# A change to a kernel

A Trainium2 kernel in raw Bass. Each change is traced through the code before it is run; then its result is given, and at the end why.

## The inputs

The reference program's inputs, by name, type and shape:

~~~text
L0_attn_x: float32 [1, 1024, 256]
L0_attn_w_qkv: float32 [256, 768]
L0_attn_w_out: float32 [256, 256]
L0_attn_decay_param: float32 [16]
L0_ffn_router_w: float32 [8, 256]
L0_ffn_w_gate_up: float32 [8, 256, 1024]
L0_ffn_w_down: float32 [8, 512, 256]
L0_ffn_shared_gate_up: float32 [256, 1024]
L0_ffn_shared_down: float32 [512, 256]
~~~

## The kernel

This version passes the check below. Parts that the changes do not touch are left out, as marked.

~~~python
from contextlib import ExitStack
import concourse.bass as bass
from concourse import mybir
ALU = mybir.AluOpType
ACT = mybir.ActivationFunctionType
AX = mybir.AxisListType
F32 = mybir.dt.float32
F32R = mybir.dt.float32r
BF16 = mybir.dt.bfloat16
I32 = mybir.dt.int32
P = 128
HEADS = 16
EPS_LN = 1e-5
EPS_DEN = 1e-6
SLOTS = 144
SQ = 32
NSQ = (SLOTS + SQ - 1) // SQ
WARM = 14
STRIP = 32
POOL_SCALED = 3
def build(nc, x, w_qkv, w_out, decay_param, router_w, w_gate_up, w_down, shared_gate_up, shared_down, out):
    _, T, D = x.shape
    E, _, F2 = w_gate_up.shape
    F = F2 // 2
    NT = T // P
    KC = D // P
    FC = F // P
    NH = T // 512
    TH = NT // NH
    HC = HEADS // KC
    HD = D // HEADS
    TILES = (T + E * (SLOTS - 1)) // SLOTS
    STEPS = (T - 1) // SLOTS
    ROWS = (TILES + 2) * SLOTS + NSQ * SQ
    x_rows = x.rearrange("a (i p) d -> p (a i) d", p=P)
    out_rows = out.rearrange("a (i p) d -> p (a i) d", p=P)
    sorted_rows = nc.dram_tensor("sorted_rows", (ROWS, D), F32, kind="Internal").ap()
    with ExitStack() as ctx:
        def sb(name, shape, dt):
            return ctx.enter_context(nc.sbuf_tensor(name, shape, dt))
        def sem(name):
            return ctx.enter_context(nc.semaphore(name))
        ident = sb("ident", [P, P], F32)
        before = sb("before", [P, P], BF16)
        ones = sb("ones", [P, P], BF16)
        nothing = sb("nothing", [P, P], BF16)
        eps = sb("eps", [P, 1], F32)
        root_eps = sb("root_eps", [P, 1], F32)
        head_of = sb("head_of", [P, P // HC, HC], F32)
        head_row = sb("head_row", [P, P], F32R)
# ... lines 51 to 54 left out
        em = sb("em", [P, E], F32)
        em_int = sb("em_int", [P, E], I32)
        steps_int = sb("steps_int", [P, E, STEPS + 1], I32)
        steps = sb("steps", [P, E, STEPS + 1], F32)
        restart = sb("restart", [P, E, NT], F32)
        ones8 = sb("ones8", [P, E], F32)
        ZK = 16
        ZW = ROWS * D // P // ZK
# ... lines 63 to 80 left out
        is_top = sb("is_top", [P, E, NT], F32)
        cand = sb("cand", [P, E, NT], F32)
        first = sb("first", [P, NT], F32)
        chosen = sb("chosen", [P, E, NT], BF16)
        upto = sb("upto", [P, E, NT], F32)
        pos = sb("pos", [P, E, NT], F32)
        over = sb("over", [P, E, STEPS + 1], F32)
        tiles_of = sb("tiles_of", [P, E], F32)
        tiles_upto = sb("tiles_upto", [P, E], F32)
        base = sb("base", [P, E], F32)
        slot = sb("slot", [P, NT], F32)
        slot_row = sb("slot_row", [P, NT], I32)
        plan = sb("plan", [1, E], I32)
        gexp = sb("gexp", [P, NT], F32)
        gone = sb("gone", [P, NT], F32)
        gate = sb("gate", [P, NT], F32)
        wqkv = sb("wqkv", [P, KC, 3 * D], F32)
        wqkv_hi = sb("wqkv_hi", [P, KC, 3 * D], F32R)
        wqkv_lo = sb("wqkv_lo", [P, KC, 3 * D], F32R)
        wout = sb("wout", [P, KC, D], F32)
        dec_h = sb("dec_h", [HEADS, 1], F32)
        dec_in = sb("dec_in", [HEADS, 1], F32)
        dec_e = sb("dec_e", [HEADS, 1], F32)
        dec_1 = sb("dec_1", [HEADS, 1], F32)
        decay = sb("decay", [P, KC], F32)
# ... lines 106 to 109 left out
        kvsum = sb("kvsum", [P, KC, T], F32)
        att_hi = sb("att_hi", [P, KC, T], F32R)
        att_lo = sb("att_lo", [P, KC, T], F32R)
        sgu = sb("sgu", [P, KC, F2], F32)
        sgu_hi = sb("sgu_hi", [P, KC, F2], F32R)
        sgu_lo = sb("sgu_lo", [P, KC, F2], F32R)
        sdn = sb("sdn", [P, FC, D], F32)
        hT_hi = [sb(f"hT_hi{n}", [P, FC, 512], F32R) for n in range(NH)]
        hT_lo = [sb(f"hT_lo{n}", [P, FC, 512], F32R) for n in range(NH)]
        gu = [sb(f"gu{p}", [P, KC, F2], F32) for p in range(2)]
        dn = [sb(f"dn{p}", [P, FC, D], F32) for p in range(2)]
        xgT = sb("xgT", [P, KC, NSQ * SQ], F32)
        yrow = sb("yrow", [P, NSQ, SQ * KC], F32)
        gu_of = [gu[0][:, :, :], gu[1][:, :, :], xT_raw[:, :, :]]
        dn_of = [dn[0][:, :, :], dn[1][:, :, :], ez[:, :, :].rearrange("p b t -> p (b t)").rearrange("p (f d) -> p f d", f=FC)]
        early = wqkv[:, :, :].rearrange("p c n -> p (c n)")
        xg = early[:, 0:NSQ * SQ * KC].rearrange("p (j f) -> p j f", j=NSQ)
        hr = early[:, 2 * D:2 * D + FC * SLOTS].rearrange("p (f s) -> p f s", f=FC)
        lrow = early[:, 0:512]
        second_hi = wqkv_hi[:, :, :].rearrange("p c n -> p (c n)")
        second_lo = wqkv_lo[:, :, :].rearrange("p c n -> p (c n)")
        sdn_hi = second_hi[:, 0:FC * D].rearrange("p (f d) -> p f d", f=FC)
        sdn_lo = second_lo[:, 0:FC * D].rearrange("p (f d) -> p f d", f=FC)
        wout_hi = second_hi[:, FC * D:(FC + KC) * D].rearrange("p (c d) -> p c d", c=KC)
        wout_lo = second_lo[:, FC * D:(FC + KC) * D].rearrange("p (c d) -> p c d", c=KC)
# ... lines 135 to 139 left out
        def silu_of(k):
            return (act_sb if k == LAST else silu_early)[:, k % 2, :]
        y_tok = q_sb[:, :, :].rearrange("p c (j d) -> p (c j) d", d=D)
        ps = ctx.enter_context(nc.psum_tensor("ps", [P, 8, 512], F32))
        LROW = 4
        ROUTE = 5
# ... lines 146 to 184 left out
        s_slot = sem("s_slot")
        s_plan = sem("s_plan")
        s_xs = sem("s_xs")
        s_xsp = sem("s_xsp")
# ... lines 189 to 224 left out
        s_ss = sem("s_ss")
        s_sh = sem("s_sh")
        s_shh = sem("s_shh")
        s_shl = sem("s_shl")
        s_xg0 = sem("s_xg0")
        s_xg = sem("s_xg")
        s_xgc = sem("s_xgc")
        s_gup = sem("s_gup")
        s_silu = sem("s_silu")
        s_hr = sem("s_hr")
        s_down = sem("s_down")
        s_yrow = sem("s_yrow")
        s_ystore = sem("s_ystore")
        s_lastrow = sem("s_lastrow")
        s_ylast_sp = sem("s_ylast_sp")
        s_ylast_act = sem("s_ylast_act")
        s_gather = [sem(f"s_gather{i}") for i in range(NT)]
        s_acc = sem("s_acc")
        s_sum = sem("s_sum")
        s_fin = sem("s_fin")
        s_out = sem("s_out")
        s_dve = sem("s_dve")
        block = ctx.enter_context(nc.Block())
        gu_dram = w_gate_up.rearrange("e (p c) n -> e p c n", c=KC)
        dn_dram = w_down.rearrange("e (c p) n -> e p c n", p=P)
        LAST = NH * FC - 1
        gate_bank = [5, 0, 2, 5, 0, 2, 4, 2]
        DEN = 6
        HROW = 6
# ... lines 254 to 257 left out
        GATE = (0, 2, 4)
        UP = (1, 3, 7)
        PARTS = ((0, 1), (2,), (3,))
        SILU_AT = ((0, 0), (1, 0), (1, SLOTS))
        bank_user = {3: 0, 4: 1, 5: 2, 6: 3}
        def three(o, w_hi, w_lo, m_hi, m_lo, start, stop):
            nc.tensor.matmul(o, w_hi, m_hi, start=start, stop=False)
            nc.tensor.matmul(o, w_hi, m_lo, start=False, stop=False)
            return nc.tensor.matmul(o, w_lo, m_hi, start=False, stop=stop)
        def silu_part(h):
            row, col = SILU_AT[h]
            return act_sb[:, row, col:col + len(PARTS[h]) * SLOTS]
        def row_store(eng, t, q, s_store):
            rows = sorted_rows[bass.ds(t * SLOTS, NSQ * SQ), q * SQ * KC:(q + 1) * SQ * KC]
            eng.dma_start(rows.rearrange("(j p) f -> p j f", p=SQ), yrow[q * SQ:(q + 1) * SQ, :, :]).then_inc(s_store, 16)
        @block.sync
        def _(sp):
            def x_load(n):
                two = slice(2 * n, 2 * n + 2)
                sp.dma_start(x_sb[:, two, :], x_rows[:, two, :]).then_inc(s_x[n - TH // 2], 16)
            def w_load(j, s_w):
                cols = slice(j * D, (j + 1) * D)
                sp.dma_start(wqkv[:, :, cols], w_qkv.rearrange("(c p) n -> p c n", p=P)[:, :, cols]).then_inc(s_w, 16)
            for i in range(0, TH, 2):
                sp.dma_start(x_sb[:, i, :], x_rows[:, i, :]).then_inc(s_xt[i], 16)
            w_load(1, s_wk)
            sp.wait_ge(s_xt[TH - 2], 16)
# ... lines 285 to 291 left out
            sp.wait_ge(s_const, 1)
            sp.dma_start(sorted_rows.rearrange("r d -> (r d)").rearrange("(p k w) -> p k w", p=P, k=ZK),
                         zeros[:, :].unsqueeze(1).broadcast_to([P, ZK, ZW])).then_inc(s_zero, 16)
            sp.dma_start(sdn[:, :, :], shared_down.rearrange("(c p) n -> p c n", p=P)).then_inc(s_sdn, 16)
            sp.dma_start(wout[:, :, :], w_out.rearrange("(c p) n -> p c n", p=P)).then_inc(s_wout, 16)
            def expert_load(e):
                sp.dma_start(gu_of[e][:, :, :], gu_dram[e]).then_inc(s_gu[e], 16)
                sp.dma_start(dn_of[e][:, :, :], dn_dram[e]).then_inc(s_dn[e], 16)
            for e in range(2):
                expert_load(e)
            ends = []
            def sorted_load(first, s_load):
                for q in range(P // SQ):
                    rows = sorted_rows[bass.ds(first, NSQ * SQ), q * SQ * KC:(q + 1) * SQ * KC]
                    sp.dma_start(xg[q * SQ:(q + 1) * SQ, :, :], rows.rearrange("(j p) f -> p j f", p=SQ)).then_inc(s_load, 16)
            def rows_of(e):
                ends.append(sp.value_load(plan[0:1, e:e + 1], min_val=e + 1, max_val=TILES))
                with sp.Fori(ends[e - 1] if e else 0, ends[e]) as t:
                    sp.wait_ge(s_yrow, t + 1)
                    for q in range(P // SQ):
                        row_store(sp, t, q, s_ystore)
                    sp.wait_ge(s_xgc, t + 2)
                    sorted_load(t * SLOTS + 3 * SLOTS, s_xg)
            def refill(e):
                p = e % 3
                rows_of(e)
                done = ends[e]
                sp.wait_ge(s_gup, 3 * done)
                sp.dma_start(gu_of[p][:, :, :], gu_dram[e + 3]).then_inc(s_gu[p], 16)
                sp.wait_ge(s_down, done)
                sp.dma_start(dn_of[p][:, :, :], dn_dram[e + 3]).then_inc(s_dn[p], 16)
            sp.wait_ge(s_scatter, 16 * NT)
            sp.wait_ge(s_wlk, 1)
            sp.wait_ge(s_wlv, 1)
            sp.wait_ge(s_wlq, 1)
            sorted_load(SLOTS, s_xg0)
            sp.wait_ge(s_lrow, 1)
            sp.wait_ge(s_q, 2 * NH)
            expert_load(2)
            sp.wait_ge(s_plan, 1)
            sp.wait_ge(s_xgc, 1)
            sorted_load(2 * SLOTS, s_xg)
            for e in range(E - 3):
                refill(e)
            for e in range(E - 3, E):
                rows_of(e)
            sp.wait_ge(s_xg, 64 * ends[7] + 64)
            sp.wait_ge(s_lastrow, 1)
            for q in range(2):
                row_store(sp, ends[7], q, s_ylast_sp)
            for i in range(1, NT, 2):
                sp.wait_ge(s_fin, i + 1)
                sp.dma_start(out_rows[:, i, :], x_sb[:, i, :]).then_inc(s_out, 16)
            sp.wait_ge(s_out, 16 * NT)
        @block.gpsimd
        def _(pool):
            pool.memset(eps[:, :], EPS_LN)
            pool.memset(zeros[:, :], 0.0).then_inc(s_const, 1)
            pool.memset(ident[:, :], 0.0).then_inc(s_const, 1)
            pool.memset(ones[:, :], 1.0).then_inc(s_const, 1)
            pool.memset(nothing[:, :], 0.0)
            pool.memset(head_of[:, :, :], 1.0).then_inc(s_const, 1)
# ... lines 354 to 356 left out
            pool.affine_select(out=ident[:, :], in_=ident[:, :], compare_op=ALU.not_equal, fill=1.0,
                               base=0, pattern=[[-1, P]], channel_multiplier=1).then_inc(s_const, 1)
            pool.affine_select(out=before[:, :], in_=nothing[:, :], compare_op=ALU.is_gt, fill=-1.0,
                               base=0, pattern=[[1, P]], channel_multiplier=-1).then_inc(s_const, 1)
            pool.affine_select(out=head_of[:, :, :], in_=head_of[:, :, :], compare_op=ALU.is_ge, fill=0.0,
                               base=0, pattern=[[0, P // HC], [-HD, HC]], channel_multiplier=1).then_inc(s_const, 1)
            pool.affine_select(out=spread[:, :, :], in_=spread[:, :, :], compare_op=ALU.is_ge, fill=0.0,
                               base=0, pattern=[[P, KC], [1, P]], channel_multiplier=-HD).then_inc(s_const, 1)
            pool.wait_ge(s_const, 9)
            pool.affine_select(out=head_of[:, :, :], in_=head_of[:, :, :], compare_op=ALU.is_ge, fill=0.0,
                               base=HD - 1, pattern=[[0, P // HC], [HD, HC]], channel_multiplier=-1).then_inc(s_const, 1)
            pool.affine_select(out=spread[:, :, :], in_=spread[:, :, :], compare_op=ALU.is_ge, fill=0.0,
                               base=HD - 1, pattern=[[-P, KC], [-1, P]], channel_multiplier=HD).then_inc(s_const, 1)
            pool.iota(em_int[:, :], pattern=[[1, E]], base=-E, channel_multiplier=0).then_inc(s_const, 1)
            pool.iota(steps_int[:, :, :], pattern=[[0, E], [SLOTS, STEPS + 1]], base=0,
                      channel_multiplier=0).then_inc(s_const, 1)
            pool.memset(restart[:, :, :], 1.0).then_inc(s_const, 1)
            pool.memset(ones8[:, :], 1.0).then_inc(s_const, 1)
            pool.memset(yrow[:, :, :], 0.0).then_inc(s_yrow, 1)
            pool.wait_ge(s_const, 15)
            pool.memset(restart[:, :, 0:1], 0.0).then_inc(s_const, 1)
            pool.tensor_copy(em[:, :], em_int[:, :]).then_inc(s_const, 1)
            pool.tensor_copy(steps[:, :, 1:], steps_int[:, :, 1:]).then_inc(s_const, 1)
            pool.memset(steps[:, :, 0:1], -1.0).then_inc(s_const, 1)
            pool.memset(low_row4[:, :], 1.0).then_inc(s_const, 1)
            pool.wait_ge(s_const, 20)
            pool.affine_select(out=low_row4[:, :], in_=low_row4[:, :], compare_op=ALU.is_ge, fill=0.0,
                               base=-HC, pattern=[[-STRIP, P // STRIP]], channel_multiplier=1).then_inc(s_const, 1)
            pool.wait_ge(s_const, 21)
            pool.affine_select(out=low_row4[:, :], in_=low_row4[:, :], compare_op=ALU.is_ge, fill=0.0,
                               base=2 * HC - 1, pattern=[[STRIP, P // STRIP]], channel_multiplier=-1).then_inc(s_const, 1)
            pool.wait_ge(s_whq, 1)
            pool.tensor_tensor(wqkv_lo[:, :, 0:D], wqkv[:, :, 0:D], wqkv_hi[:, :, 0:D].bitcast(F32), ALU.subtract).then_inc(s_wlq, 1)
            pool.wait_ge(s_xlo, KC + 1)
            pool.tensor_tensor(xT_raw[:, 0, 512:], xT_hi[:, 0, 512:].bitcast(F32), xT_lo[:, 0, 512:].bitcast(F32), ALU.add).then_inc(s_xraw_pool, 1)
            pool.wait_ge(s_xT, NH * KC)
            pool.wait_ge(s_slot, 1)
            for i in range(POOL_SCALED):
                pool.tensor_scalar(xn[:, i, :], xn[:, i, :], gate[:, i:i + 1], None, ALU.mult).then_inc(s_xsp, 1)
            pool.wait_ge(s_zero, 16)
            for i in range(NT):
                if i < POOL_SCALED:
                    pool.wait_ge(s_xsp, i + 1)
                else:
                    pool.wait_ge(s_xs, i + 1 - POOL_SCALED)
                pool.indirect_dma_start(sorted_rows, bass.IndirectOffsetOnAxis(ap=slot_row[:, i:i + 1], axis=0),
                                        xn[:, i, :], None).then_inc(s_scatter, 16)
            pool.wait_ge(s_qkv_sum, KC)
            pool.wait_ge(s_ylast_act, 32)
            pool.wait_ge(s_ylast_sp, 32)
            for i in range(NT):
                pool.indirect_dma_start(y_tok[:, i, :], None, sorted_rows,
                                        bass.IndirectOffsetOnAxis(ap=slot_row[:, i:i + 1], axis=0)).then_inc(s_gather[i], 16)
            for i in range(NT):
                pool.wait_ge(s_gather[i], 16)
        @block.scalar
        def _(act):
            A = nc.scalar.activation
            def norm(n):
                act.wait_ge(s_rstd, n + 1)
                for i in range(n * TH + 3, (n + 1) * TH):
                    A(xn[:, i, :], x_sb[:, i, :], ACT.Identity, scale=rstd[:, i:i + 1], bias=shift[:, i:i + 1]).then_inc(s_xna, 1)
            def x_hi(n):
                for c in range(KC):
                    act.wait_ge(s_xT, n * KC + c + 1)
                    A(xT_hi[:, c, n * 512:(n + 1) * 512], ps[:, 4 + c, :], ACT.Copy).then_inc(s_xhi, 1)
# ... lines 423 to 452 left out
            def scale_tokens(tiles):
                act.wait_ge(s_slot, 1)
                for i in tiles:
                    A(xn[:, i, :], xn[:, i, :], ACT.Identity, scale=gate[:, i:i + 1]).then_inc(s_xs, 1)
# ... lines 457 to 479 left out
            def hidden_hi(k):
                act.wait_ge(s_sh, k + 1)
                A(hT_hi[k // FC][:, k % FC, :], h_sb[:, k % 2, :], ACT.Copy).then_inc(s_shh, 1)
            def gate_silu(k):
                act.wait_ge(s_sg, 2 * k + 1)
                if k >= 2:
                    act.wait_ge(s_sh, k - 1)
                A(silu_of(k), ps[:, gate_bank[k], :], ACT.Silu).then_inc(s_ss, 1)
            act.wait_ge(s_plan, 1)
            for k in range(LAST):
                gate_silu(k)
                if k == 0:
                    total = act.value_load(plan[0:1, E - 1:E], min_val=E, max_val=TILES)
                if k == FC - 1:
                    act.wait_ge(s_sdn, 16)
# ... lines 495 to 500 left out
                if k == FC + 1:
                    act.wait_ge(s_den, 1)
                    A(den_h, ps[:, DEN, :], ACT.Copy).then_inc(s_denc, 1)
            def expert_tile(t):
                for h in range(3):
                    act.wait_ge(s_gup, 3 * t + (h + 1))
                    A(silu_part(h), ps[:, GATE[h], 0:len(PARTS[h]) * SLOTS], ACT.Silu).then_inc(s_silu, 1)
            hidden_hi(LAST - 1)
            expert_tile(0)
            expert_tile(1)
            expert_tile(2)
            expert_tile(3)
            expert_tile(4)
            act.wait_ge(s_rden, 4)
            A(rden_hi, rden, ACT.Identity, scale=high_row[:, 0:1]).then_inc(s_rhigh, 1)
            expert_tile(5)
            expert_tile(6)
            with act.Fori(E - 1, total) as t:
                expert_tile(t)
            def attention_hi(g):
                c, cols = g % KC, slice(g // KC * 512, (g // KC + 1) * 512)
                act.wait_ge(s_att, g + 1)
                A(att_hi[:, c, cols], kvsum[:, c, cols], ACT.Copy).then_inc(s_atth, 1)
            act.wait_ge(s_lastrow, 1)
            for q in range(2, P // SQ):
                row_store(act, total, q, s_ylast_act)
            attention_hi(0)
            gate_silu(LAST)
            attention_hi(1)
            attention_hi(2)
            hidden_hi(LAST)
            attention_hi(3)
            for i in range(0, NT, 2):
                act.wait_ge(s_fin, i + 1)
                act.dma_start(out_rows[:, i, :], x_sb[:, i, :]).then_inc(s_out, 16)
        @block.vector
        def _(dve):
            steps_done = [0]
            def mark(ins):
                steps_done[0] += 1
                ins.then_inc(s_dve, 1)
                return steps_done[0]
            def need(step):
                dve.wait_ge(s_dve, step)
            def link(ins):
                need(mark(ins))
            V = nc.vector
            def statistics(i):
                if i < TH:
                    dve.wait_ge(s_xt[i], 16)
                elif i % 2 == 0:
                    dve.wait_ge(s_x[(i - TH) // 2], 16)
                return V.bn_stats(bn[:, i, :], x_sb[:, i, :])
            def aggregate(i):
                return V.bn_aggr(mv[:, i, :], bn[:, i, :])
            def variances(n, tiles):
                for i in tiles:
                    ins = aggregate(i)
                ins.then_inc(s_var, 1)
                dve.wait_ge(s_var, n + 1)
                h = slice(n * TH, (n + 1) * TH)
                V.tensor_scalar(ve[:, h], mv[:, h, 1], EPS_LN, None, ALU.add)
            def normalise(n):
                h = slice(n * TH, (n + 1) * TH)
                dve.wait_ge(s_sd, n + 1)
                link(V.reciprocal(rs[:, h], sd[:, h]))
                link(V.scalar_tensor_tensor(rt[:, h], rs[:, h], -0.5, rs[:, h], ALU.mult, ALU.mult))
                link(V.tensor_tensor(rt[:, h], rt[:, h], ve[:, h], ALU.mult))
                link(V.scalar_tensor_tensor(rstd[:, h], rt[:, h], 1.5, rs[:, h], ALU.add, ALU.mult))
                V.scalar_tensor_tensor(shift[:, h], mv[:, h, 0], -1.0, rstd[:, h], ALU.mult, ALU.mult).then_inc(s_rstd, 1)
                for i in range(n * TH, n * TH + 3):
                    V.tensor_scalar(xn[:, i, :], x_sb[:, i, :], mv[:, i, 0:1], rstd[:, i:i + 1], ALU.subtract, ALU.mult).then_inc(s_xn, 1)
            def x_lo(n):
                cols = slice(n * 512, (n + 1) * 512)
                for c in range(KC):
                    dve.wait_ge(s_xhi, 2 * n + c + 1)
                    V.tensor_tensor(xT_lo[:, c, cols], ps[:, 4 + c, :], xT_hi[:, c, cols].bitcast(F32), ALU.subtract).then_inc(s_xlo, 1)
            def w_lo(j):
                cols = slice(j * D, (j + 1) * D)
                return V.tensor_tensor(wqkv_lo[:, :, cols], wqkv[:, :, cols], wqkv_hi[:, :, cols].bitcast(F32), ALU.subtract)
            em_b = em[:, :].unsqueeze(2).broadcast_to([P, E, NT])
            flat = "p e i -> p (e i)"
            def choose():
                dve.wait_ge(s_logit, 1)
                link(V.tensor_reduce(logits[:, :, :], logit_ps, AX.X, ALU.add))
                V.tensor_reduce(top[:, :], logits[:, :, :].rearrange("p e i -> p i e"), AX.X, ALU.max).then_inc(s_top, 1)
                dve.wait_ge(s_top, 1)
                link(V.tensor_tensor(is_top[:, :, :], logits[:, :, :], top[:, :].unsqueeze(1).broadcast_to([P, E, NT]), ALU.is_equal))
                dve.wait_ge(s_const, 18)
                link(V.tensor_tensor(cand[:, :, :], is_top[:, :, :], em_b, ALU.mult))
                link(V.tensor_reduce(first[:, :], cand[:, :, :].rearrange("p e i -> p i e"), AX.X, ALU.min))
                V.tensor_tensor(chosen[:, :, :], em_b, first[:, :].unsqueeze(1).broadcast_to([P, E, NT]), ALU.is_equal).then_inc(s_chosen, 1)
            def place():
                dve.wait_ge(s_rank, 1)
                V.tensor_copy(decay[:, :], ps[:, ROUTE, 256:256 + KC]).then_inc(s_decay, 1)
                up = mark(V.tensor_tensor_scan(upto[:, :, :].rearrange(flat), restart[:, :, :].rearrange(flat), count_ps, 0.0, ALU.mult, ALU.add))
                dve.wait_ge(s_gexp, 1)
                one = mark(V.tensor_scalar(gone[:, :], gexp[:, :], 1.0, None, ALU.add))
                need(up)
                more = mark(V.tensor_tensor(over[:, :, :], upto[:, :, NT - 1:NT].broadcast_to([P, E, STEPS + 1]), steps[:, :, :], ALU.is_gt))
# ... lines 601 to 611 left out
                link(V.tensor_reduce(slot[:, :], pos[:, :, :].rearrange("p e i -> p i e"), AX.X, ALU.add))
                V.tensor_scalar(slot_row[:, :], slot[:, :], float(SLOTS), None, ALU.add).then_inc(s_slot, 1)
                V.tensor_copy(plan[:, :], tiles_upto[0:1, :]).then_inc(s_plan, 1)
            for i in range(TH):
                here = mark(statistics(i))
# ... lines 617 to 640 left out
            def half(a):
                return a % 2, slice(a // 2 * 512, (a // 2 + 1) * 512)
            def k_scan(a):
                c, cols = half(a)
                dve.wait_ge(s_kv, a + 1)
                dve.wait_ge(s_decay, 1)
                if a >= KC:
                    dve.wait_ge(s_ks, a - KC + 1)
                V.tensor_tensor_scan(ksum[:, c, cols], decay[:, c:c + 1].broadcast_to([P, 512]), ksum[:, c, cols],
                                     ksum[:, c, cols.start - 1:cols.start] if a >= KC else 0.0, ALU.mult, ALU.add).then_inc(s_ks, 1)
            def weight_lo(h):
                dve.wait_ge(s_shi, h + 1)
                V.tensor_tensor(sgu_lo[:, h, :], sgu[:, h, :], sgu_hi[:, h, :].bitcast(F32), ALU.subtract).then_inc(s_slo, 1)
            for a in range(2 * NH):
                c, cols = half(a)
                dve.wait_ge(s_er, 2 * a + 1)
                V.scalar_tensor_tensor(ksum[:, c, cols], ps[:, qkv_bank[3 * a], :], 1.0, ez[:, 0, :], ALU.add, ALU.max).then_inc(s_k, 1)
                dve.wait_ge(s_qkv, 3 * a + 2)
                dve.wait_ge(s_k, a + 1)
                V.tensor_tensor(kvsum[:, c, cols], ksum[:, c, cols], ps[:, qkv_bank[3 * a + 1], :], ALU.mult).then_inc(s_kv, 1)
                if a == 2 * NH - 1:
                    k_scan(0)
                if a == 1:
                    place()
                dve.wait_ge(s_er, 2 * a + 2)
                V.scalar_tensor_tensor(q_sb[:, c, cols], ps[:, qkv_bank[3 * a + 2], :], 1.0, ez[:, 1, :], ALU.add, ALU.max).then_inc(s_q, 1)
                if a == 0:
                    weight_lo(0)
# ... lines 669 to 672 left out
            def kv_scan(a):
                c, cols = half(a)
                dve.wait_ge(s_kv, a + 1)
                if a >= KC:
                    dve.wait_ge(s_kvs, a - KC + 1)
                V.tensor_tensor_scan(kvsum[:, c, cols], decay[:, c:c + 1].broadcast_to([P, 512]), kvsum[:, c, cols],
                                     kvsum[:, c, cols.start - 1:cols.start] if a >= KC else 0.0, ALU.mult, ALU.add).then_inc(s_kvs, 1)
            def q_ksum(a):
                c, cols = half(a)
                dve.wait_ge(s_ks, 2 * NH)
                dve.wait_ge(s_q, a + 1)
                V.tensor_tensor(ksum[:, c, cols], q_sb[:, c, cols], ksum[:, c, cols], ALU.mult).then_inc(s_qk, 1)
            def hidden_lo(k):
                dve.wait_ge(s_shh, k + 1)
                V.tensor_tensor(hT_lo[k // FC][:, k % FC, :], h_sb[:, k % 2, :], hT_hi[k // FC][:, k % FC, :].bitcast(F32), ALU.subtract).then_inc(s_shl, 1)
            def hidden(k):
                dve.wait_ge(s_ss, k + 1)
                dve.wait_ge(s_sg, 2 * k + 2)
                if k >= 2:
                    dve.wait_ge(s_shl, k - 1)
                V.tensor_tensor(h_sb[:, k % 2, :], silu_of(k), ps[:, gate_bank[k] + 1, :], ALU.mult).then_inc(s_sh, 1)
            def sorted_in():
                V.transpose(xgT[:, :, :], xg.rearrange("p j (f c) -> p c j f", c=KC)).then_inc(s_xgc, 1)
            dve.wait_ge(s_slo, KC)
            dve.wait_ge(s_plan, 1)
            for k in range(LAST):
                hidden(k)
                if k < 2:
                    k_scan(k + 2)
                elif k < 4:
                    q_ksum(2 * (k - 2))
                    q_ksum(2 * (k - 2) + 1)
                elif k == 4:
                    total = dve.value_load(plan[0:1, E - 1:E], min_val=E, max_val=TILES)
                elif k == 5:
                    dve.wait_ge(s_xg0, 64)
                    sorted_in()
                if k >= 1:
                    hidden_lo(k - 1)
            hidden_lo(LAST - 1)
            def rows_out(t, s_done):
                dve.wait_ge(s_down, t)
                dve.wait_ge(s_ystore, 64 * t)
                V.transpose(yrow[:, :, :].rearrange("p j (f c) -> p c j f", c=KC), ps[:, 5:7, 0:NSQ * SQ]).then_inc(s_done, 1)
            def expert_part(t, h):
                f, width = PARTS[h][0], len(PARTS[h])
                dve.wait_ge(s_silu, 3 * t + (h + 1))
                V.tensor_tensor(hr[:, f:f + width, :].rearrange("p f s -> p (f s)"), silu_part(h),
                                ps[:, UP[h], 0:width * SLOTS], ALU.mult).then_inc(s_hr, 1)
            def expert_tile(t, first=False):
                if not first:
                    rows_out(t, s_yrow)
                expert_part(t, 0)
                expert_part(t, 1)
                dve.wait_ge(s_xg, 64 * t + 64)
                dve.wait_ge(s_gup, 3 * t + 3)
                sorted_in()
                expert_part(t, 2)
            def head_reciprocals(part):
                cols = slice(part * P, (part + 1) * P)
                V.reciprocal(rden[:, cols], den_h[:, cols]).then_inc(s_rden, 1)
            def attention(g):
                c, cols = g % KC, slice(g // KC * 512, (g // KC + 1) * 512)
                dve.wait_ge(s_spread, g + 1)
                dve.wait_ge(s_qkv_sum, KC)
                V.tensor_tensor(kvsum[:, c, cols], kvsum[:, c, cols], ps[:, spread_bank[g], :], ALU.mult).then_inc(s_att, 1)
            def attention_lo(g):
                c, cols = g % KC, slice(g // KC * 512, (g // KC + 1) * 512)
                dve.wait_ge(s_spread, NH * KC)
                dve.wait_ge(s_atth, g + 1)
                V.tensor_tensor(att_lo[:, c, cols], kvsum[:, c, cols], att_hi[:, c, cols].bitcast(F32), ALU.subtract).then_inc(s_attl, 1)
            expert_tile(0, first=True)
            dve.wait_ge(s_denc, 1)
            link(V.tensor_scalar(den_h, den_h, EPS_DEN, None, ALU.max))
            kv_scan(0)
            kv_scan(1)
            expert_tile(1)
            kv_scan(2)
            kv_scan(3)
            expert_tile(2)
            head_reciprocals(0)
            dve.wait_ge(s_phi, 2)
            V.tensor_tensor(sdn_lo, sdn[:, :, :], sdn_hi.bitcast(F32), ALU.subtract).then_inc(s_plo, 1)
            expert_tile(3)
            head_reciprocals(1)
            head_reciprocals(2)
            dve.wait_ge(s_const, 22)
            link(V.tensor_reduce(low_row[:, :], low_row4[:, :], AX.X, ALU.add))
            link(V.tensor_scalar(high_row[:, :], low_row[:, :], -2.0, 1.0, ALU.mult, ALU.add))
            V.tensor_tensor(wout_lo, wout[:, :, :], wout_hi.bitcast(F32), ALU.subtract).then_inc(s_plo, 1)
            expert_tile(4)
            head_reciprocals(3)
            for c in range(KC):
                dve.wait_ge(s_kvs, 2 * NH)
                V.tensor_tensor(kvsum[:, c, :], q_sb[:, c, :], kvsum[:, c, :], ALU.mult).then_inc(s_qkv_sum, 1)
            expert_tile(5)
            dve.wait_ge(s_rhigh, 1)
            V.scalar_tensor_tensor(rden_split, rden, low_row[:, 0:1], rden_hi.bitcast(F32), ALU.mult, ALU.add).then_inc(s_rsplit, 1)
            expert_tile(6)
            with dve.Fori(E - 1, total) as t:
                expert_tile(t)
            rows_out(total, s_lastrow)
            attention(0)
            attention(1)
            attention(2)
            hidden(LAST)
            attention(3)
            hidden_lo(LAST)
            for g in range(NH * KC):
                attention_lo(g)
            def rows_add(i):
                dve.wait_ge(s_gather[i], 16)
                V.tensor_tensor(x_sb[:, i, :], x_sb[:, i, :], y_tok[:, i, :], ALU.add).then_inc(s_sum, 1)
            def dense_add(i):
                dve.wait_ge(s_acc, i + 1)
                dve.wait_ge(s_sum, i + 1)
                V.tensor_tensor(x_sb[:, i, :], x_sb[:, i, :], ps[:, i, 0:D], ALU.add).then_inc(s_fin, 1)
            for i in range(NT):
                rows_add(i)
# ... lines 792 to 794 left out
        def _(pe):
            mm = nc.tensor.matmul
            tr = nc.tensor.transpose
            def transpose_tokens(n):
                if n:
                    pe.wait_ge(s_xraw_act, KC)
                for c in range(KC):
                    for j in (0, 3, 1, 2):
                        if c == 0:
                            if j == 3:
                                pe.wait_ge(s_xna, n + 1)
                            else:
                                pe.wait_ge(s_xn, 3 * n + j + 1)
                        ins = tr(ps[:, 4 + c, j * P:(j + 1) * P], xn[:, n * TH + j, c * P:(c + 1) * P], ident[:, :])
                    ins.then_inc(s_xT, 1)
            def router_logits():
                pe.wait_ge(s_rhi, 1)
                pe.wait_ge(s_xraw_pool, 1)
                pe.wait_ge(s_xraw_dve, 1)
                for g in range(NH * KC):
                    n, c = g // KC, g % KC
                    ins = mm(ps[g * STRIP:(g + 1) * STRIP, LROW, :], rT[:, c, :], xT_raw[:, c, n * 512:(n + 1) * 512], start=True, stop=True)
                ins.then_inc(s_lrow, 1)
            def transpose_logits():
                pe.wait_ge(s_lcopy, 1)
                out_of = ps[:, ROUTE, :].rearrange("p (n j r) -> p j n r", n=NH, j=TH)
                for j in range(TH):
                    ins = tr(out_of[:, j], lrow[:, j * P:(j + 1) * P], ident[:, :])
                ins.then_inc(s_logit, 1)
            def ranks():
                pe.wait_ge(s_dech, 1)
                pe.wait_ge(s_chosen, 1)
                for c in range(KC):
                    mm(ps[:, ROUTE, 256 + c:257 + c], spread[:, c, :], dec_h[:, :], start=True, stop=True)
                pick = chosen[:, :, :].rearrange("p e i -> p (e i)")
                mm(rank_ps, before[:, :], pick, start=True, stop=True)
                mm(count_ps, ones[:, :], pick, start=True, stop=True).then_inc(s_rank, 1)
            def qkv_tile(t):
                a, j = t // 3, (1, 2, 0)[t % 3]
# ... lines 834 to 853 left out
                def hi_hi():
                    for kc in range(KC):
                        if t == 0:
                            pe.wait_ge(s_xhi, kc + 1)
                        mm(o, wqkv_hi[:, kc, cols], xT_hi[:, kc, rows], start=(kc == 0), stop=False)
                def hi_lo(last):
                    for kc in range(KC):
                        if t == 0:
                            pe.wait_ge(s_xlo, kc + 1)
                        ins = mm(o, wqkv_hi[:, kc, cols], xT_lo[:, kc, rows], start=False, stop=last and kc == KC - 1)
                    return ins
                def lo_hi(last):
                    if t < 3:
                        pe.wait_ge((s_wlk, s_wlv, s_wlq)[t], 1)
                    for kc in range(KC):
                        ins = mm(o, wqkv_lo[:, kc, cols], xT_hi[:, kc, rows], start=False, stop=last and kc == KC - 1)
                    return ins
# ... lines 871 to 901 left out
            def head_sums():
                pe.wait_ge(s_qk, NH * KC)
                pe.wait_ge(s_sh, FC)
                for g in range(NH * KC):
                    n, c = g // KC, g % KC
                    ins = mm(ps[g * STRIP:(g + 1) * STRIP, DEN, :], head_of[:, 0:STRIP // HC, :].rearrange("p b h -> p (b h)"),
                             ksum[:, c, n * 512:(n + 1) * 512], start=True, stop=True)
                ins.then_inc(s_den, 1)
            def spread_reciprocals():
                pe.wait_ge(s_rsplit, 1)
                pe.wait_ge(s_hrowc, 1)
                for g in range(NH * KC):
                    rows = slice(g * STRIP, g * STRIP + 2 * HC)
                    mm(ps[:, spread_bank[g], :], head_row[rows, :], rden_split[rows, :], start=True, stop=True).then_inc(s_spread, 1)
            pe.wait_ge(s_const, 3)
            with pe.Fori(0, WARM) as _i:
# ... lines 918 to 934 left out
            def read_end():
                e = len(ends)
                ends.append(pe.value_load(plan[0:1, e:e + 1], min_val=e + 1, max_val=TILES))
            pe.wait_ge(s_plan, 1)
            for k in range(LAST):
                for u in range(2):
# ... lines 941 to 946 left out
            for e in range(E):
                p = e % 3
                pe.wait_ge(s_gu[p], 16 * (e // 3) + 16)
                with pe.Fori(ends[e - 1] if e else 0, ends[e]) as t:
                    pe.wait_ge(s_xgc, t + 1)
                    for h in range(3):
# ... lines 953 to 961 left out
                        ins.then_inc(s_gup, 1)
                    pe.wait_ge(s_yrow, t + 1)
                    pe.wait_ge(s_dn[p], 16 * (e // 3) + 16)
                    for h in range(3):
# ... lines 966 to 972 left out
            def shared_down(i, fs):
                n, rows = i // TH, slice(i % TH * P, (i % TH + 1) * P)
                for f in fs:
                    three(ps[:, i, 0:D], hT_hi[n][:, f, rows], hT_lo[n][:, f, rows], sdn_hi[:, f, :], sdn_lo[:, f, :], f == 0, False)
            def attention_out(i):
                rows = slice(i * P, (i + 1) * P)
                for c in range(KC):
                    ins = three(ps[:, i, 0:D], att_hi[:, c, rows], att_lo[:, c, rows], wout_hi[:, c, :], wout_lo[:, c, :], False, c == KC - 1)
                ins.then_inc(s_acc, 1)
            pe.wait_ge(s_silu, 3 * total)
            pe.wait_ge(s_hr, 3 * total)
            pe.wait_ge(s_xgc, total + 1)
            spread_reciprocals()
            shared_tile(LAST, 0)
# ... lines 987 to 989 left out
            for i in range(NT):
# ... lines 991 to 996 left out
                if i == 5:
                    pe.wait_ge(s_lastrow, 1)
                shared_down(i, range(FC))
            pe.wait_ge(s_plo, 2)
# ... lines 1001 to 1003 left out
_INS = ['L0_attn_x', 'L0_attn_w_qkv', 'L0_attn_w_out', 'L0_attn_decay_param', 'L0_ffn_router_w', 'L0_ffn_w_gate_up',
        'L0_ffn_w_down', 'L0_ffn_shared_gate_up', 'L0_ffn_shared_down']
_OUTS = [((1, 1024, 256), 'float32')]
def kernel(**inputs):
# ... lines 1008 to 1013 left out
    for name in _INS:
        a = _np.ascontiguousarray(inputs[name])
        arrays[f"in_{name}_dram"] = a
        args.append(nc.dram_tensor(f"in_{name}_dram", a.shape, _mybir.dt.from_np(a.dtype), kind="ExternalInput").ap())
    for i, (shape, dtype) in enumerate(_OUTS):
        dt = _mybir.dt.from_np(_np.dtype(dtype))
        args.append(nc.dram_tensor(f"out_{i}_dram", shape, dt, kind="ExternalOutput").ap())
# ... lines 1021 to 1024 left out
~~~

## The check

Each version is built for the chip and then run in the instruction-level simulator with its race detector on. The run must end, and the outputs must be finite and agree with the reference within bounds. A version can fail by a data race, a semaphore race, a deadlock, NaN or inf, wrong values, a read of memory that it has not written, or a refusal by the build. The simulator fills memory that was never written with NaN and refuses most reads of bytes that still belong to an earlier tile.

## Change 1, to the kernel above

~~~diff
--- before.py
+++ after.py
@@ -90,6 +90,12 @@
         base = sb("base", [P, E], F32)
         slot = sb("slot", [P, NT], F32)
         slot_row = sb("slot_row", [P, NT], I32)
+        bounds_int = sb("bounds_int", [P, TILES - 1], I32)
+        bounds = sb("bounds", [P, TILES - 1], F32)
+        past = sb("past", [P, NT, TILES - 1], F32)
+        tile_at = sb("tile_at", [P, NT], F32)
+        done_at = sb("done_at", [P, NT], F32)
+        done_row = sb("done_row", [P, NT], I32)
         plan = sb("plan", [1, E], I32)
         gexp = sb("gexp", [P, NT], F32)
         gone = sb("gone", [P, NT], F32)
@@ -119,7 +125,7 @@
         gu = [sb(f"gu{p}", [P, KC, F2], F32) for p in range(2)]
         dn = [sb(f"dn{p}", [P, FC, D], F32) for p in range(2)]
         xgT = sb("xgT", [P, KC, NSQ * SQ], F32)
-        yrow = sb("yrow", [P, NSQ, SQ * KC], F32)
+        yrow = sb("yrow", [P, 3, NSQ, SQ * KC], F32)
         gu_of = [gu[0][:, :, :], gu[1][:, :, :], xT_raw[:, :, :]]
         dn_of = [dn[0][:, :, :], dn[1][:, :, :], ez[:, :, :].rearrange("p b t -> p (b t)").rearrange("p (f d) -> p f d", f=FC)]
         early = wqkv[:, :, :].rearrange("p c n -> p (c n)")
@@ -234,7 +240,11 @@
         s_hr = sem("s_hr")
         s_down = sem("s_down")
         s_yrow = sem("s_yrow")
-        s_ystore = sem("s_ystore")
+        s_ystore = [sem(f"s_ystore{b}") for b in range(2)]
+        s_yloop = sem("s_yloop")
+        s_yfree = sem("s_yfree")
+        s_bounds = sem("s_bounds")
+        s_done_row = sem("s_done_row")
         s_lastrow = sem("s_lastrow")
         s_ylast_sp = sem("s_ylast_sp")
         s_ylast_act = sem("s_ylast_act")
@@ -267,9 +277,9 @@
         def silu_part(h):
             row, col = SILU_AT[h]
             return act_sb[:, row, col:col + len(PARTS[h]) * SLOTS]
-        def row_store(eng, t, q, s_store):
-            rows = sorted_rows[bass.ds(t * SLOTS, NSQ * SQ), q * SQ * KC:(q + 1) * SQ * KC]
-            eng.dma_start(rows.rearrange("(j p) f -> p j f", p=SQ), yrow[q * SQ:(q + 1) * SQ, :, :]).then_inc(s_store, 16)
+        def row_store(eng, t, b, q, s_store):
+            rows = sorted_rows[bass.ds(t * (NSQ * SQ) - NSQ * SQ, NSQ * SQ), q * SQ * KC:(q + 1) * SQ * KC]
+            eng.dma_start(rows.rearrange("(j p) f -> p j f", p=SQ), yrow[q * SQ:(q + 1) * SQ, b, :, :]).then_inc(s_store, 16)
         @block.sync
         def _(sp):
             def x_load(n):
@@ -307,9 +317,6 @@
             def rows_of(e):
                 ends.append(sp.value_load(plan[0:1, e:e + 1], min_val=e + 1, max_val=TILES))
                 with sp.Fori(ends[e - 1] if e else 0, ends[e]) as t:
-                    sp.wait_ge(s_yrow, t + 1)
-                    for q in range(P // SQ):
-                        row_store(sp, t, q, s_ystore)
                     sp.wait_ge(s_xgc, t + 2)
                     sorted_load(t * SLOTS + 3 * SLOTS, s_xg)
             def refill(e):
@@ -335,10 +342,10 @@
                 refill(e)
             for e in range(E - 3, E):
                 rows_of(e)
-            sp.wait_ge(s_xg, 64 * ends[7] + 64)
             sp.wait_ge(s_lastrow, 1)
             for q in range(2):
-                row_store(sp, ends[7], q, s_ylast_sp)
+                row_store(sp, ends[7], 1, q, s_ylast_sp)
+            sp.wait_ge(s_xg, 64 * ends[7] + 64)
             for i in range(1, NT, 2):
                 sp.wait_ge(s_fin, i + 1)
                 sp.dma_start(out_rows[:, i, :], x_sb[:, i, :]).then_inc(s_out, 16)
@@ -372,7 +379,11 @@
                       channel_multiplier=0).then_inc(s_const, 1)
             pool.memset(restart[:, :, :], 1.0).then_inc(s_const, 1)
             pool.memset(ones8[:, :], 1.0).then_inc(s_const, 1)
-            pool.memset(yrow[:, :, :], 0.0).then_inc(s_yrow, 1)
+            pool.sem_inc(s_yrow, 1)
+            pool.sem_inc(s_yfree, 1)
+            pool.iota(bounds_int[:, :], pattern=[[SLOTS, TILES - 1]], base=SLOTS, channel_multiplier=0).then_inc(s_bounds, 1)
+            pool.wait_ge(s_bounds, 1)
+            pool.tensor_copy(bounds[:, :], bounds_int[:, :]).then_inc(s_bounds, 1)
             pool.wait_ge(s_const, 15)
             pool.memset(restart[:, :, 0:1], 0.0).then_inc(s_const, 1)
             pool.tensor_copy(em[:, :], em_int[:, :]).then_inc(s_const, 1)
@@ -401,12 +412,27 @@
                     pool.wait_ge(s_xs, i + 1 - POOL_SCALED)
                 pool.indirect_dma_start(sorted_rows, bass.IndirectOffsetOnAxis(ap=slot_row[:, i:i + 1], axis=0),
                                         xn[:, i, :], None).then_inc(s_scatter, 16)
+            pool.wait_ge(s_plan, 1)
+            total = pool.value_load(plan[0:1, E - 1:E], min_val=E, max_val=TILES)
+            for t in range(1, E - 1):
+                pool.wait_ge(s_yrow, t + 1)
+                for q in range(P // SQ):
+                    row_store(pool, t, (t - 1) % 2, q, s_ystore[(t - 1) % 2])
+            with pool.Fori(E - 1, total) as t:
+                pool.wait_ge(s_yrow, t + 1)
+                for q in range(P // SQ):
+                    row_store(pool, t, 2, q, s_yloop)
+                pool.wait_ge(s_yloop, 64 * t - 64 * (E - 2))
+                pool.sem_inc(s_yfree, 1)
+            for b in range(2):
+                pool.wait_ge(s_ystore[b], 64 * ((E - 1 - b) // 2))
             pool.wait_ge(s_qkv_sum, KC)
+            pool.wait_ge(s_done_row, 1)
             pool.wait_ge(s_ylast_act, 32)
             pool.wait_ge(s_ylast_sp, 32)
             for i in range(NT):
                 pool.indirect_dma_start(y_tok[:, i, :], None, sorted_rows,
-                                        bass.IndirectOffsetOnAxis(ap=slot_row[:, i:i + 1], axis=0)).then_inc(s_gather[i], 16)
+                                        bass.IndirectOffsetOnAxis(ap=done_row[:, i:i + 1], axis=0)).then_inc(s_gather[i], 16)
             for i in range(NT):
                 pool.wait_ge(s_gather[i], 16)
         @block.scalar
@@ -523,7 +549,7 @@
                 A(att_hi[:, c, cols], kvsum[:, c, cols], ACT.Copy).then_inc(s_atth, 1)
             act.wait_ge(s_lastrow, 1)
             for q in range(2, P // SQ):
-                row_store(act, total, q, s_ylast_act)
+                row_store(act, total, 1, q, s_ylast_act)
             attention_hi(0)
             gate_silu(LAST)
             attention_hi(1)
@@ -710,18 +736,15 @@
                 if k >= 1:
                     hidden_lo(k - 1)
             hidden_lo(LAST - 1)
-            def rows_out(t, s_done):
+            def rows_out(t, b, s_done):
                 dve.wait_ge(s_down, t)
-                dve.wait_ge(s_ystore, 64 * t)
-                V.transpose(yrow[:, :, :].rearrange("p j (f c) -> p c j f", c=KC), ps[:, 5:7, 0:NSQ * SQ]).then_inc(s_done, 1)
+                V.transpose(yrow[:, b, :, :].rearrange("p j (f c) -> p c j f", c=KC), ps[:, 5:7, 0:NSQ * SQ]).then_inc(s_done, 1)
             def expert_part(t, h):
                 f, width = PARTS[h][0], len(PARTS[h])
                 dve.wait_ge(s_silu, 3 * t + (h + 1))
                 V.tensor_tensor(hr[:, f:f + width, :].rearrange("p f s -> p (f s)"), silu_part(h),
                                 ps[:, UP[h], 0:width * SLOTS], ALU.mult).then_inc(s_hr, 1)
-            def expert_tile(t, first=False):
-                if not first:
-                    rows_out(t, s_yrow)
+            def expert_tile(t):
                 expert_part(t, 0)
                 expert_part(t, 1)
                 dve.wait_ge(s_xg, 64 * t + 64)
@@ -741,37 +764,52 @@
                 dve.wait_ge(s_spread, NH * KC)
                 dve.wait_ge(s_atth, g + 1)
                 V.tensor_tensor(att_lo[:, c, cols], kvsum[:, c, cols], att_hi[:, c, cols].bitcast(F32), ALU.subtract).then_inc(s_attl, 1)
-            expert_tile(0, first=True)
+            def first_tile(t):
+                if t >= 3:
+                    dve.wait_ge(s_ystore[(t - 1) % 2], 64 * ((t - 1) // 2))
+                if t:
+                    rows_out(t, (t - 1) % 2, s_yrow)
+                expert_tile(t)
+            first_tile(0)
             dve.wait_ge(s_denc, 1)
             link(V.tensor_scalar(den_h, den_h, EPS_DEN, None, ALU.max))
             kv_scan(0)
             kv_scan(1)
-            expert_tile(1)
+            first_tile(1)
             kv_scan(2)
             kv_scan(3)
-            expert_tile(2)
+            first_tile(2)
             head_reciprocals(0)
             dve.wait_ge(s_phi, 2)
             V.tensor_tensor(sdn_lo, sdn[:, :, :], sdn_hi.bitcast(F32), ALU.subtract).then_inc(s_plo, 1)
-            expert_tile(3)
+            first_tile(3)
             head_reciprocals(1)
             head_reciprocals(2)
             dve.wait_ge(s_const, 22)
             link(V.tensor_reduce(low_row[:, :], low_row4[:, :], AX.X, ALU.add))
             link(V.tensor_scalar(high_row[:, :], low_row[:, :], -2.0, 1.0, ALU.mult, ALU.add))
             V.tensor_tensor(wout_lo, wout[:, :, :], wout_hi.bitcast(F32), ALU.subtract).then_inc(s_plo, 1)
-            expert_tile(4)
+            first_tile(4)
             head_reciprocals(3)
+            dve.wait_ge(s_bounds, 2)
+            link(V.tensor_tensor(past[:, :, :], slot[:, :].unsqueeze(2).broadcast_to([P, NT, TILES - 1]),
+                                 bounds[:, :].unsqueeze(1).broadcast_to([P, NT, TILES - 1]), ALU.is_ge))
+            link(V.tensor_reduce(tile_at[:, :], past[:, :, :], AX.X, ALU.add))
+            link(V.scalar_tensor_tensor(done_at[:, :], tile_at[:, :], float(NSQ * SQ - SLOTS), slot[:, :], ALU.mult, ALU.add))
+            V.tensor_copy(done_row[:, :], done_at[:, :]).then_inc(s_done_row, 1)
             for c in range(KC):
                 dve.wait_ge(s_kvs, 2 * NH)
                 V.tensor_tensor(kvsum[:, c, :], q_sb[:, c, :], kvsum[:, c, :], ALU.mult).then_inc(s_qkv_sum, 1)
-            expert_tile(5)
+            first_tile(5)
             dve.wait_ge(s_rhigh, 1)
             V.scalar_tensor_tensor(rden_split, rden, low_row[:, 0:1], rden_hi.bitcast(F32), ALU.mult, ALU.add).then_inc(s_rsplit, 1)
-            expert_tile(6)
+            first_tile(6)
             with dve.Fori(E - 1, total) as t:
+                dve.wait_ge(s_yfree, t - (E - 2))
+                rows_out(t, 2, s_yrow)
                 expert_tile(t)
-            rows_out(total, s_lastrow)
+            dve.wait_ge(s_ystore[1], 64 * ((E - 2) // 2))
+            rows_out(total, 1, s_lastrow)
             attention(0)
             attention(1)
             attention(2)
~~~

### Trace

1. Diff by hunk.
 - New SBUF tensors `bounds_int`, `bounds`, `past`, `tile_at`, `done_at`, `done_row`.
 - `yrow` grows to three buffers.
 - `s_ystore` becomes two semaphores; `s_yloop`, `s_yfree`, `s_bounds`, `s_done_row` are new.
 - `row_store` takes a buffer `b` and writes DRAM rows from `t*160 - 160`.
 - SP loses the per-tile stores; its last store moves ahead of the `s_xg` wait.
 - Pool loses the `yrow` memset, gains two `sem_inc`, an iota and a copy, then all stores but the last, and gathers by `done_row`.
 - ACT's last store uses buffer 1.
 - DVE: `rows_out` takes `b`, `first_tile` handles tiles 0 to 6, and the `done_row` chain is added.

2. Constants. T = 1024, D = 256, E = 8, KC = 2, NT = 8, NSQ*SQ = 160. TILES = (1024 + 1144)//144 = 15. ROWS = 17*144 + 160 = 2608. `plan` bounds `total` to 8..15.

3. Does the gather row name the row that was stored? Tile k is loaded from (k+1)*144, and `slot_row` is slot + 144, so slot s lies in tile s//144 at offset s%144. `row_store` with t = k+1 writes from 160k. `bounds` holds 144, 288, ..., 2016 (14 values). `past` under `is_ge` sums to s//144. `done_at` = 16*(s//144) + s = 160k + s%144. For s = 143 this is 143, for s = 144 it is 160, for s = 2159 it is 14*160 + 143 = 2383. The rows match, and every value is an integer exact in fp32, so the I32 copy is exact.

4. Can a store overwrite input rows not yet loaded? Store t writes rows 160(t-1) to 160t-1. It waits `s_yrow` at t+1, which `rows_out(t)` supplies. By then `expert_tile(t-1)` has passed `dve.wait_ge(s_xg, 64 * t + 64)` with t-1, so 64t: loads 1 to t have landed. Load 0 landed at `s_xg0`. The next load, tile t+1, starts at row 144(t+2). Overlap needs 160t > 144t + 288, hence t > 18, and t is at most 15. At t = 15: end 2400 against start 2448. Later loads lie higher still, so a lagging store is harmless too. This also covers moving SP's last store ahead of `s_xg`: the load of tile total+1 may be in flight, but its rows are disjoint.

5. Do stores meet each other or leave the tensor? Regions of 160 rows at a stride of 160 are disjoint, with columns split by q. The highest end is 2400, below 2608. The lowest, t = 1, starts at 0. Scatters are over first: SP waits `s_scatter` at 16*NT before loading, and every store follows loads. The zero fill precedes the scatters through `pool.wait_ge(s_zero, 16)`.

6. Buffers 0 and 1, early tiles. Store t uses (t-1)%2, so t = 1, 3, 5 take 0 and t = 2, 4, 6 take 1. `first_tile(3)` waits `s_ystore[0]` at 64 (store 1), tile 4 waits `[1]` at 64 (store 2), tile 5 `[0]` at 128 (store 3), tile 6 `[1]` at 128 (store 4). Could two stores in flight share one semaphore and meet a wait early? The Trainium skill's DMA page warns of exactly that for a shared semaphore. Here store 3 cannot issue until `rows_out(3)`, which follows the full 64 of store 1, so each semaphore has only one group of four DMAs in flight, and every wait asks for the full sum.

7. Buffer 2, the loop. At t = 7 DVE waits `s_yfree` at 7-6 = 1, given by Pool's initial `sem_inc`. Pool then stores and waits `s_yloop` at 64*7 - 384 = 64, then increments. At t = 8 DVE waits 2. At t = 14 it waits 8, after seven passes, and Pool waits `s_yloop` at 512 = 8*64. The PSUM page warns that a sequencer increment does not mark completion of earlier engine work; here it stands behind `pool.wait_ge(s_yloop, ...)`, so completion is already established. All `s_yfree` increments come from one queue.

8. The last rows. `dve.wait_ge(s_ystore[1], 64 * ((E - 2) // 2))` is 192, covering stores 2, 4, 6. Buffer 1 is then rewritten and stored by SP (q 0, 1) and ACT (q 2, 3) after `s_lastrow`. Nothing writes buffer 1 later.

9. The removed memset. Did it supply bytes that nothing else writes? `rows_out` writes `[P, 2, 5, 32]`, 320 elements, from `ps[:, 5:7, 0:160]`; one buffer is 5*64 = 320 elements, so each store reads a fully written buffer. The PSUM columns read are the same as earlier. The count 1 it gave `s_yrow` now comes from `pool.sem_inc(s_yrow, 1)`. PE's first wait is at 1, and DVE's first increment follows `s_down` at 1, which needs PE past that wait, so two sources cannot swap.

10. Can the engines lock up? Pool finishes the scatters before any expert work, then waits `s_plan` (set by DVE in `place`), and store 1 needs `rows_out(1)`. DVE first needs Pool at tile 3, for store 1. DVE at t = 8 needs store 7, which needs `rows_out(7)`, already issued. The `s_qkv_sum` wait follows the stores, and DVE raises it between tiles 4 and 5. SP's loop now needs only `s_xgc` at t+2, from `sorted_in` of tile t+1 in `expert_tile(t)`; that needs `s_xg` at 64t+64, from load t+1, issued one trip earlier. No cycle appears.

11. Gather. Pool has waited `s_yloop` through the last trip, `s_ystore[0]` at 64*(7//2) = 192, `s_ystore[1]` at 64*(6//2) = 192, and both `s_ylast`. `done_row` is covered by `s_done_row`. `y_tok` aliases `q_sb`, whose last reader is still covered by `s_qkv_sum`. A load still in flight only reads DRAM.

12. The new chain. Iota to copy on Pool crosses `pool.wait_ge(s_bounds, 1)`; DVE waits 2. Each DVE result is taken through `link`, which closes the same-engine read-after-write that the VectorE page calls unsafe. `slot` was linked in `place`. All operands of the DVE part are SBUF fp32 on 128 partitions, with the last write I32. `s_const` counts are untouched, since the removed memset counted on `s_yrow`.

13. Operands of the moved stores. They are plain, same-dtype SBUF to DRAM DMAs with partitions in dim 0, legal from Pool; last runs are 64 fp32. Each `row_store` has at most 160 runs per side.

14. Space. Growth is 2560 bytes for `yrow`, 448 for `past`, and under 250 for the rest, about 3.2 KiB per partition. The total cannot be formed, since allocations in lines 51 to 54, 63 to 80 and 106 to 109 are left out. The kernel is visibly large, so this stays a residual risk.

15. Weighing. No race, count fault, deadlock or wrong row was found. The riskiest new access is the Pool store into rows that earlier held inputs; step 4's `s_xg` wait and the 2400 < 2448 margin close it. A pass is the forecast, with a space refusal as the main remaining doubt.

Verdict before the run: it passes the check (chance of passing: 84 in 100).

### Result

The version passed the check. It also gave the right result on a Trainium2 chip.

## Why change 1 passed

A near version failed with a semaphore race:

~~~text
SemaphoreRace: DVE (I-1207) waits for semaphore $195 s_ystore >= 64, which can be met by Pool (I-584) (incremented it to 16), Pool (I-585) (incremented it to 32), Pool (I-586) (incremented it to 48), Pool (I-587) (incremented it to 64) and also by Pool (I-589) (incremented it to 80), Pool (I-590) (incremented it to 96), Pool (I-591) (incremented it to 112), Pool (I-592) (incremented it to 128): on hardware the wait may pass after either.
~~~

From that version to this one (the hunks that bear on the fault; 6 others are left out):

~~~diff
--- before.py
+++ after.py
@@ -242,6 +241,7 @@
         s_down = sem("s_down")
         s_yrow = sem("s_yrow")
-        s_ystore = sem("s_ystore")
+        s_ystore = [sem(f"s_ystore{b}") for b in range(2)]
         s_yloop = sem("s_yloop")
+        s_yfree = sem("s_yfree")
         s_bounds = sem("s_bounds")
         s_done_row = sem("s_done_row")
@@ -418,11 +418,13 @@
                 pool.wait_ge(s_yrow, t + 1)
                 for q in range(P // SQ):
-                    row_store(pool, t, (t - 1) % 2, q, s_ystore)
+                    row_store(pool, t, (t - 1) % 2, q, s_ystore[(t - 1) % 2])
             with pool.Fori(E - 1, total) as t:
                 pool.wait_ge(s_yrow, t + 1)
                 for q in range(P // SQ):
                     row_store(pool, t, 2, q, s_yloop)
-                pool.wait_ge(s_yloop, 64 * t - 64 * (E - 3))
-            pool.wait_ge(s_ystore, 64 * (E - 2))
+                pool.wait_ge(s_yloop, 64 * t - 64 * (E - 2))
+                pool.sem_inc(s_yfree, 1)
+            for b in range(2):
+                pool.wait_ge(s_ystore[b], 64 * ((E - 1 - b) // 2))
             pool.wait_ge(s_qkv_sum, KC)
             pool.wait_ge(s_done_row, 1)
@@ -765,5 +767,5 @@
             def first_tile(t):
                 if t >= 3:
-                    dve.wait_ge(s_ystore, 64 * (t - 2))
+                    dve.wait_ge(s_ystore[(t - 1) % 2], 64 * ((t - 1) // 2))
                 if t:
                     rows_out(t, (t - 1) % 2, s_yrow)
~~~

The easiest place to break was the reuse of a `yrow` buffer while two stores are in flight. Each `row_store` set is four DMAs, each adding 16, and Pool issues store 2 without waiting for store 1.

The near version counted both buffers on one `s_ystore`, and DVE waited `64 * (t - 2)`, so 64 at tile 3. The message names that wait: it can be met by I-584 to I-587 (16 to 64), and also by I-589 to I-592 (80 to 128). These are likely stores 1 and 2. Partial completions of both could sum to 64 while store 1 still reads buffer 0. The skill's DMA page states the rule: two DMAs in flight on one semaphore can fill each other's count, so each slot in flight needs its own.

The lines that differ are `s_ystore = [sem(f"s_ystore{b}") for b in range(2)]`, the store's `s_ystore[(t - 1) % 2]`, and `dve.wait_ge(s_ystore[(t - 1) % 2], 64 * ((t - 1) // 2))`. Tiles 3 and 4 now wait 64 on their own buffer, and tiles 5 and 6 wait 128. Store 3 cannot issue until `rows_out(3)`, which follows store 1's full 64, so only one set per semaphore is in flight.

In the loop, `s_yfree` now signals DVE after Pool's own `s_yloop` wait. The message does not speak of that part.

The trace in hindsight. Step 6 decided it: it raised the shared-semaphore question and closed it by the per-buffer waits and the order through `rows_out(3)`. Recounted: row 2383 for slot 2159; store end 2400 against load start 2448; the `s_yfree` wait of 8 at t = 14; `s_yloop` 512; 192 on each `s_ystore`. Step 14 left space open because allocations are not printed; the pass settles that the tensors fit. Steps 9 and 10 lean on `s_down` and PE lines that are partly left out.

To carry over. When a single store buffer becomes several with stores in flight together, check that no buffer's reuse wait can be met by stores that it does not count: for example, it counts a semaphore that only that buffer's stores raise, and the next store on it cannot issue until the wait has passed or the stores that the wait counts have completed; or it counts a signal that the storing engine sends behind its own full wait for those stores, as `s_yfree` does here.
